# A change to a kernel

A Trainium2 kernel in raw Bass. Each change is traced through the code before it is run; then its result is given, and at the end why.

## The inputs

From the reference program:

~~~python
kernel_name = 'mk_adaln_d2_jaxref_r8_2eeb36'
~~~

The reference program's inputs, by name, type and shape:

~~~text
L0_attn_x: float32 [16, 512, 128]
L0_attn_Wq: float32 [128, 512]
L0_attn_Wk: float32 [128, 512]
L0_attn_Wv: float32 [128, 512]
L0_attn_Wout: float32 [512, 128]
L0_attn_bout: float32 [128]
L0_ffn_w_gate: float32 [128, 8]
L0_ffn_w_expert: float32 [128, 128]
L0_ffn_b_expert: float32 [128]
L0_c: float32 [16, 128]
L0_wmod: float32 [128, 768]
L1_attn_Wq: float32 [128, 128]
L1_attn_Wk: float32 [128, 128]
L1_attn_Wv: float32 [128, 128]
L1_attn_bias_table: float32 [255, 16]
L1_attn_ln_gamma: float32 [128]
L1_attn_ln_beta: float32 [128]
L1_ffn_w_router: float32 [128, 8]
L1_ffn_w_gating: float32 [128, 8]
L1_ffn_w_gate: float32 [8, 128, 512]
L1_ffn_w_up: float32 [8, 128, 512]
L1_ffn_w_down: float32 [8, 512, 128]
L1_c: float32 [16, 128]
L1_wmod: float32 [128, 768]
~~~

## The kernel

This version passes the check below. Parts that the changes do not touch are left out, as marked.

~~~python
import numpy as np
import concourse.bass as bass
from concourse import mybir
from concourse.alu_op_type import AluOpType as ALU
from contextlib import ExitStack
F32 = mybir.dt.float32
F32R = mybir.dt.float32r
I32 = mybir.dt.int32
ACT = mybir.ActivationFunctionType
X = mybir.AxisListType.X
B, S, D = 16, 512, 128
P = 128
NC = S // P
EPS = 1e-5
H0, DH0 = 8, 64
PAIRS = H0 // 2
E0, CAP = 8, 100
SCALE0 = DH0 ** -0.5
H1 = 16
DH1 = D // H1
G, HG = 4, 4
QR = HG * DH1
SCALE1 = D ** -0.5
TAB = 255
E1, FF = 8, 512
FC = FF // P
TEMP = 0.1
# ... lines 28 to 44 stand in the diff
            steps.append(("mt0", p + 1))
        steps.append(("pv0", p, NC - 1))
    return steps + [("z0", PAIRS - 1)]
def attention1_steps():
    steps = [("proj1", 0)] + [("max1", 0, k) for k in (0, 1)] + [("v1",)]
    steps += [("max1", 0, k) for k in (2, 3, 4)] + [("proj1", 1)]
    steps += [("max1", 0, k) for k in (5, 6, 7)] + [("tv",), ("mt1", 0)]
    for g in range(G):
        for jc in range(NC):
            steps.append(("sc1", g, jc, 0))
            if jc:
                steps.append(("pv1", g, jc - 1))
            if g + 1 < G:
                steps.append(("max1", g + 1, 2 * jc))
            steps.append(("sc1", g, jc, 1))
            if g + 1 < G:
                steps.append(("max1", g + 1, 2 * jc + 1))
            if jc == 1 and 0 < g < G - 1:
                steps.append(("nat", g - 1))
        if g + 2 < G:
            steps.append(("proj1", g + 2))
        if g + 1 < G:
            steps.append(("mt1", g + 1))
        steps.append(("pv1", g, NC - 1))
        if g == G - 1:
            steps.append(("nat", g - 1))
        steps.append(("d1", g))
    return steps + [("nat", G - 1)]
def mixture_steps():
    steps = []
    for n in range(NF + 2):
        if n < NF:
            steps.append(("gu", n))
        if n >= 2:
            steps.append(("down", n - 2))
    return steps
# ... lines 81 to 98 stand in the diff
        steps.append(s)
        steps += AFTER.get(s, [])
        for _ in range(CHUNKS.get(s, 0)):
# ... lines 102 to 108 stand in the diff
UNITS = {"gates": 1, "ht": 1, "v0": 1, "proj0": 1, "max0": 1, "mt0": 1, "sc0": 1, "z0": 1, "out0": 1,
         "gate0": 1, "pos": 1, "v1": 1, "tv": 1, "proj1": 1, "max1": 1, "mt1": 1, "sc1": 1, "d1": 1,
         "nat": 1, "route": 1, "gu": 1}
class Phase:
    def __init__(self, steps, a, f):
        self.steps, self.a, self.f = steps, a, f
        using = [s for s in steps if s[0] in UNITS]
        first = -len(using) % NU
        self.slot, self.before, last = {}, {}, [None] * NU
        for n, s in enumerate(using):
            u = (first + n) % NU
# ... lines 120 to 123 left out
class Signal:
    def __init__(self, sem, per, base=0):
        self.sem, self.per, self.base = sem, per, base
    def wait(self, eng, batch, n=0):
        assert -self.per <= n < self.per
        if isinstance(batch, int) and batch * self.per + n + 1 <= 0:
            return
        eng.wait_ge(self.sem, batch * self.per + (n + 1 + self.base))
class Chain:
    def __init__(self, sem, per):
        self.sem, self.per, self.n = sem, per, 0
    def start(self):
        self.n = 0
    def link(self, ins):
        self.n += 1
        ins.then_inc(self.sem, 1)
    def wait(self, eng, batch):
        eng.wait_ge(self.sem, batch * self.per + self.n)
    def end(self):
        assert self.n == self.per, (self.sem, self.n)
def build_program(nc, x, cT, wmod, wqkv0, wout0, bout0, wg0, we0, be0, wqk1, wv1T, table, t_last,
                  gamma, beta, wr1, wgu1, wd1, out):
    ctx = ExitStack()
    with ctx:
# ... lines 148 to 154 left out
        wo = sb("wo", [P, PAIRS, D])
# ... lines 156 to 159 left out
        w1 = sb("w1", [P, 2, 2, G, 3, QR], F32R)
# ... lines 161 to 165 left out
        wgu = sb("wgu", [P, E1, 2, FF])
# ... lines 167 to 182 left out
        gates = sb("gates", [P, 4, D])
# ... lines 184 to 188 left out
        nrm = sb("nrm", [P, NC, D])
# ... lines 190 to 192 left out
        xres = sb("xres", [P, NC, D])
# ... lines 194 to 196 left out
        PS = sb("PS", [P, 2, S])
        oT = sb("oT", [P, PAIRS, S])
        att = sb("att", [P, NC, D])
# ... lines 200 to 204 left out
        sc4 = sb("sc4", [P, 8, NC])
        cs = sb("cs", [P, NC, E0])
        oh = sb("oh", [P, NC, E0])
        tv = sb("tv", [P, D])
        ks = sb("ks", [96, S], F32R)
        rz1 = sb("rz1", [P, NC, HG])
        g1 = sb("g1", [P, D])
        fT = sb("fT", [P, 2, S], F32R)
        xf = sb("xf", [P, NC, D])
        gbf = sb("gbf", [P, D])
        cw = sb("cw", [P, NC, E1])
        hs = sb("hs", [P, 4, S])
        acc = sb("acc", [P, NC, D])
        ws = sb("ws", [P, 2, 2, 2, FF // 2], F32R)
        V1 = V[:, :, :].rearrange("p c (h m) -> p c h m", h=H1)
        X1 = [qk[:, i, 0, 0, :] for i in range(2)]
        K1 = [qk[:, i, 2:4, :, :].rearrange("p a b n -> p (a b) n") for i in range(2)]
        OT = [oT[:, 0:2, :].rearrange("p a n -> p (a n)")[:, 0:S + 2 * P],
              oT[:, 2:4, :].rearrange("p a n -> p (a n)")[:, 0:S + 2 * P]]
        rz0 = nrm[:, :, :].rearrange("p c d -> p (c d)")
        half = PS[:, 1, :].rearrange("p (k d) -> p k d", k=4)
        vt = PS[:, 0, :].rearrange("p (c d) -> p c d", c=NC)
        fn = acc
        fh = hs[:, 0, :]
        stage = Pt[:, :, :, :].rearrange("p a b n -> p (a b n)")
        raw0 = stage[:, 0:1536]
        rawm = stage[:, 1536:2560].rearrange("p (a b) -> p a b", a=8)
        raw1 = stage[:, 2560:2816].rearrange("p (a b) -> p a b", a=2)
        rawt = stage[0:H1, 2816:3200]
        craw = stage[:, 3200:3200 + 2 * B].rearrange("p (a b) -> p a b", a=2)
        cth = stage[:, 3232:3232 + 2 * B].rearrange("p (a b) -> p a b", a=2)
        t0 = stage[0:H1, 3264:3265]
        tabx = nc.dram_tensor("tabx", (H1, 384), F32).ap()
        ring = [ctx.enter_context(nc.psum_tensor(f"ring{u}", [P, 2, S], F32)) for u in range(NU)]
        O = ctx.enter_context(nc.psum_tensor("O", [P, S], F32))
# ... lines 240 to 244 left out
        s_ffn = sem("loaded_ffn")
# ... lines 246 to 260 left out
        proj0_ps = signal("proj0_ps", PAIRS)
        max0_ps = signal("max0_ps", 4 * PAIRS)
        mt0_ps = signal("mt0_ps", PAIRS)
        sc0_ps = signal("sc0_ps", NC * PAIRS)
        pv0_ps = signal("pv0_ps", NC * PAIRS)
        z0_ps = signal("z0_ps", PAIRS)
        out0_ps = signal("out0_ps", 1)
# ... lines 268 to 271 left out
        proj1_ps = signal("proj1_ps", G)
        max1_ps = signal("max1_ps", 8 * G)
        mt1_ps = signal("mt1_ps", G)
        sc1_ps = signal("sc1_ps", 2 * NC * G)
        pv1_ps = signal("pv1_ps", NC * G)
        d1_ps = signal("d1_ps", G)
        nat_ps = signal("nat_ps", G)
        route_ps = signal("route_ps", 1)
        gu_ps = signal("gu_ps", NF)
        down_ps = signal("down_ps", NF)
# ... lines 282 to 286 left out
        hi0_up = signal("hi0_up", 4 * PAIRS)
        m0_up = signal("m0_up", PAIRS)
        p0_up = signal("p0_up", NC * PAIRS)
        oc0_up = signal("oc0_up", PAIRS)
# ... lines 291 to 293 left out
        hi1_up = signal("hi1_up", 2 * G)
        m1_up = signal("m1_up", G)
        p1_up = signal("p1_up", 2 * NC * G)
        ot1_up = signal("ot1_up", 2 * G)
        er_up = signal("er_up", 2)
        wshi_up = signal("wshi_up", 2 * E1)
        th_up = signal("th_up", NF)
        gates_up = signal("gates_up", 1)
# ... lines 302 to 307 left out
        lo0_up = signal("lo0_up", 4 * PAIRS)
        max0_up = signal("max0_up", 4 * PAIRS)
        rz0_up = signal("rz0_up", PAIRS)
        o0_up = signal("o0_up", PAIRS)
        ga0_up = signal("ga0_up", 1)
# ... lines 313 to 315 left out
        y0_up = signal("y0_up", 1)
        lo1_up = signal("lo1_up", 2 * G)
        max1_up = signal("max1_up", 8 * G)
        att_up = signal("att_up", G)
# ... lines 320 to 322 left out
        hs_up = signal("hs_up", NF)
        acc_up = signal("acc_up", E1)
        fout_up = signal("fout_up", 1, 1)
        dve_a = Chain(sem("vector_a"), 25)
        dve_f = Chain(sem("vector_f"), NF + 20)
# ... lines 328 to 332 left out
        ps0_up = signal("ps0_up", 3 * PAIRS)
        ones1_up = signal("ones1_up", 1)
        vt_up = signal("vt_up", 1)
        km_up = signal("km_up", HG * G)
# ... lines 337 to 339 left out
        ws_up = signal("ws_up", 2 * E1)
        pool_a = Chain(sem("pool_a"), 2)
        hold_a = Chain(sem("pool_hold_a"), 8)
        hold_f = Chain(sem("pool_hold_f"), 1)
        x_in = signal("x_in", 16)
        dup0 = [[signal(f"dup0_{i}{h}", 32 * PAIRS // 2) for h in range(2)] for i in range(2)]
        stored = signal("stored", 16, 16)
        def freed_by(s):
            k = s[0]
            if k == "gates":
                return gates_up, 0
            if k == "ht":
                return {0: (hhi_up, 0), 1: (h32_up, 1), 2: (hhi_up, 1), 3: (hhif_up, 0)}[s[1]]
            if k == "v0":
                return v0_up, s[1]
            if k == "proj0":
                return lo0_up, 4 * s[1] + 3
            if k == "max0":
                return max0_up, 4 * s[1] + s[2]
            if k == "mt0":
                return m0_up, s[1]
            if k == "sc0":
                return p0_up, NC * s[1] + s[2]
            if k == "z0":
                return rz0_up, s[1]
            if k == "out0":
                return ga0_up, 0
            if k == "gate0":
                return y0_up, 0
            if k == "pos":
                return kept_up, 0
            if k == "v1":
                return v1_up, 0
            if k == "tv":
                return tv_up, 0
            if k == "proj1":
                return lo1_up, 2 * s[1] + 1
            if k == "max1":
                return max1_up, 8 * s[1] + s[2]
            if k == "mt1":
                return m1_up, s[1]
            if k == "sc1":
# ... lines 382 to 386 left out
            if k == "route":
# ... lines 388 to 391 left out
        def run(eng, parts, chains=()):
            def walk(phase):
                for c in chains:
                    c.start()
                for s in phase.steps:
                    if s[0] in parts:
                        parts[s[0]](phase, *s[1:])
            walk(first)
            with eng.Fori(1, B) as t:
                walk(Phase(LOOP_STEPS, t, t - 1))
            walk(last)
# ... lines 403 to 409 stand in the diff
        @block.sync
        def _(sp):
            xv = x.rearrange("b (c p) d -> b p c d", p=P)
            ov = out.rearrange("b (c p) d -> b p c d", p=P)
            sp.dma_start(xin[:, :, :], xv[0]).then_inc(x_in.sem, 16)
            sp.dma_start(craw, cT).then_inc(s_mod, 16)
            sp.dma_start(rawm.rearrange("p (l k) d -> p l k d", l=2)[:, :, 0:2, :],
                         wmod[:, :, 0:2, :]).then_inc(s_mod, 16)
            sp.dma_start(rawm.rearrange("p (l k) d -> p l k d", l=2)[:, :, 2:4, :],
                         wmod[:, :, 3:5, :]).then_inc(s_mod, 16)
# ... lines 420 to 432 left out
            sp.dma_start(wgu[:, :, :, :], wgu1).then_inc(s_ffn, 16)
            sp.dma_start(wd[:, :, :, :], wd1).then_inc(s_ffn, 16)
# ... lines 435 to 446 left out
            def proj0(ph, p):
                t, i = ph.a, p % 2
                for h in range(2):
                    r, o = (slice(0, 64), slice(64, 128)) if h == 0 else (slice(64, 128), slice(0, 64))
                    hi0_up.wait(sp, t, 4 * p + h)
                    sp.dma_start(as32(qk[0:64, i, 2, h, :]), as32(qk[r, i, 0, h, :])
                                 ).then_inc(dup0[i][h].sem, 16)
                    hi0_up.wait(sp, t, 4 * p + 2 + h)
                    sp.dma_start(as32(qk[o, i, 1, h, :]), as32(qk[r, i, 1, h, :])
                                 ).then_inc(dup0[i][h].sem, 16)
            def down(ph, n):
                if n == NF - 1:
                    fout_up.wait(sp, ph.f, 0)
                    sp.dma_start(ov[ph.f], acc[:, :, :]).then_inc(stored.sem, 16)
            run(sp, {"load": load, "proj0": proj0, "down": down})
            sp.wait_ge(stored.sem, 16 * (B + 1))
        @block.gpsimd
        def _(pool):
# ... lines 465 to 470 left out
            pool.affine_select(out=upper[:, :], in_=upper[:, :], compare_op=ALU.is_ge, fill=0.0,
                               base=0, pattern=[[1, P]], channel_multiplier=-1).then_inc(s_gconst, 1)
            for qd in range(3):
                for lo in (True, False):
                    mk = mask[QR * qd:QR * qd + QR, :]
                    pool.affine_select(out=mk, in_=mk, compare_op=ALU.is_ge, fill=0.0,
# ... lines 477 to 484 left out
            def hold(chain, batch):
                if chain.n or (chain is hold_a and not isinstance(batch, int)):
                    chain.wait(pool, batch)
                k = int(chain is hold_f)
                chain.link(pool.tensor_tensor(idle[0:1, k:k + 1], neghalf[0:1, 0:1], neghalf[0:1, 0:1],
                                              ALU.mult))
            def keep(ph):
                fout_up.wait(pool, ph.f, -1)
                hold(hold_f, ph.f)
                pool.tensor_copy(gbf[:, :], gates[:, 3, :]).then_inc(gbf_up.sem, 1)
                pool.tensor_copy(modf[:, :], modb[:, 6:8]).then_inc(gbf_up.sem, 1)
            def mod(ph):
# ... lines 497 to 502 left out
                hold(hold_a, ph.a)
# ... lines 504 to 506 left out
            def sel(ph):
                for i in range(2):
                    sc1_ps.wait(pool, ph.a, -9 if i == 0 else -1)
                    hold(hold_a, ph.a)
                    pool.tensor_copy(qk[0:96, i, 3, :, :], ident[0:96, 64:66].unsqueeze(2)
                                     .broadcast_to([96, 2, S])).then_inc(sel_up.sem, 1)
            def xp(ph):
                t = ph.a
                gates_up.wait(pool, t, 0)
# ... lines 516 to 519 left out
                pool.tensor_tensor(gbo[:, :], gates[:, 0, :], bo[:, :], ALU.mult).then_inc(pool_a.sem, 1)
                pool_a.n += 1
                pool_a.wait(pool, t)
                pool.tensor_tensor(xres[:, :, :], xin[:, :, :], gbo[:, :].unsqueeze(1).broadcast_to([P, NC, D]),
                                   ALU.add).then_inc(xp_up.sem, 1)
            def ln(ph, n):
# ... lines 526 to 528 left out
            def pv0(ph, p, jc):
                t = ph.a
                if jc == 0:
                    return
                p0_up.wait(pool, t, NC * p + jc)
                if jc == 1:
                    if p:
                        z0_ps.wait(pool, t, p - 1)
                    pool.tensor_tensor(PS[:, :, :], Pt[:, 0, :, :], Pt[:, 1, :, :], ALU.add
                                       ).then_inc(ps0_up.sem, 1)
                else:
                    ps0_up.wait(pool, t, 3 * p + jc - 2)
                    pool.tensor_tensor(PS[:, :, :], PS[:, :, :], Pt[:, jc, :, :], ALU.add
                                       ).then_inc(ps0_up.sem, 1)
            def out0(ph):
                out0_ps.wait(pool, ph.a)
                hold(hold_a, ph.a)
                pool.memset(V1[:, :, :, DH1:], 1.0).then_inc(ones1_up.sem, 1)
            def v1(ph):
                t = ph.a
                v1_up.wait(pool, t)
                pool.tensor_tensor(vt.rearrange("p c (h m) -> p c h m", h=H1), V1[:, :, :, 0:DH1],
                                   t254[:, :, :].unsqueeze(1).broadcast_to([P, NC, H1, DH1]),
                                   ALU.mult).then_inc(vt_up.sem, 1)
            def tv_step(ph):
                t = ph.a
                pool.tensor_tensor(g1[:, :], gates[:, 2, :], gam[:, :], ALU.mult).then_inc(g1_up.sem, 1)
                pool.tensor_tensor(gbo[:, :], gates[:, 2, :], bet[:, :], ALU.mult).then_inc(pool_a.sem, 1)
                pool_a.n += 1
                pool_a.wait(pool, t)
                nrm_up.wait(pool, t, 2)
                pool.tensor_tensor(xres[:, :, :], xres[:, :, :],
                                   gbo[:, :].unsqueeze(1).broadcast_to([P, NC, D]), ALU.add
                                   ).then_inc(xb_up.sem, 1)
            def proj1(ph, g):
                t = ph.a
                lo1_up.wait(pool, t, 2 * g + 1)
                hold(hold_a, ph.a)
                for h in range(HG):
                    pool.tensor_scalar(K1[g % 2][0:96, h, :], as32(ks[:, :]), mask[:, h:h + 1], 1.0,
                                       ALU.mult, ALU.mult).then_inc(km_up.sem, 1)
# ... lines 570 to 581 stand in the diff
                pool.tensor_copy(K1[i][96:128, :, :],
                                 ident[96:128, 96:96 + HG].unsqueeze(2).broadcast_to([32, HG, S])
# ... lines 584 to 590 stand in the diff
            act.wait_ge(s_mod, 80)
            act.activation(cth, craw, TANH, scale=0.5).then_inc(s_th, 1)
            def ht(ph, l):
                t = ph.a
                u = unit(ph, "ht", l)
                if l == 3:
                    htf_ps.wait(act, ph.f)
                    gbf_up.wait(act, ph.f, 1)
                    s, c = modf[:, 0:1], modf[:, 1:2]
                    act.activation(fh, u[:, 0, :], ID, bias=s, scale=c).then_inc(h32f_up.sem, 1)
                    act.activation(fT[:, 0, :], u[:, 0, :], ID, bias=s, scale=c).then_inc(hhif_up.sem, 1)
# ... lines 602 to 610 left out
            def v0(ph, i):
# ... lines 612 to 614 left out
                act.activation(V[:, 2 * i:2 * i + 2, :], unit(ph, "v0", i)[:, :, :], COPY).then_inc(v0_up.sem, 1)
            def proj0(ph, p):
                proj0_ps.wait(act, ph.a, p)
                u, i = unit(ph, "proj0", p), p % 2
# ... lines 619 to 622 left out
            def mt0(ph, p):
                mt0_ps.wait(act, ph.a, p)
                u = unit(ph, "mt0", p)
                act.activation(qk[64:66, p % 2, 2, :, :], u[0:2, 0, :].unsqueeze(1).broadcast_to([2, 2, S]),
                               COPY).then_inc(m0_up.sem, 1)
            def sc0(ph, p, jc):
                t = ph.a
                sc0_ps.wait(act, t, NC * p + jc)
                if p == 0:
                    pv1_ps.wait(act, t, -1)
                else:
                    pv0_ps.wait(act, t, NC * (p - 1) + jc)
                    ps0_up.wait(act, t, 3 * (p - 1) + max(jc - 1, 0))
                act.activation(Pt[:, jc, :, :], unit(ph, "sc0", p, jc)[:, :, :], EXP,
                               scale=SCALE0).then_inc(p0_up.sem, 1)
            def z0(ph, p):
                pv0_ps.wait(act, ph.a, NC * p + NC - 1)
                nat_ps.wait(act, ph.a, -1)
                act.activation(oT[:, p, :], O[:, :], COPY).then_inc(oc0_up.sem, 1)
            def gate0(ph):
                d0_up.wait(act, ph.a)
                act.activation(sm2[:, :, 0, :], sm[:, :, 0, :], EXP).then_inc(e0_up.sem, 1)
            def v1(ph):
                v1_ps.wait(act, ph.a)
                u = unit(ph, "v1")
                act.activation(V1[:, :, :, 0:DH1], u[:, 0, :].rearrange("p (c h m) -> p c h m", c=NC, h=H1),
                               COPY).then_inc(v1_up.sem, 1)
            def tv_step(ph):
                tv_ps.wait(act, ph.a)
                act.activation(tv[:, :], unit(ph, "tv")[:, 0, 0:D], COPY).then_inc(tv_up.sem, 1)
            def proj1(ph, g):
                t = ph.a
                proj1_ps.wait(act, t, g)
                u = unit(ph, "proj1", g)
# ... lines 657 to 660 left out
            def mt1(ph, g):
                mt1_ps.wait(act, ph.a, g)
                act.activation(X1[g % 2][96:100, :], unit(ph, "mt1", g)[0:4, 0, :], COPY).then_inc(m1_up.sem, 1)
            def sc1(ph, g, jc, hp):
                t, n = ph.of("sc1", g, jc, hp), 2 * (NC * g + jc) + hp
                sc1_ps.wait(act, t, n)
                if n >= 4:
                    pv1_ps.wait(act, t, (n - 4) // 2)
                act.activation(Pt[:, n % 4, :, :], unit(ph, "sc1", g, jc, hp)[:, :, :], EXP,
                               scale=SCALE1).then_inc(p1_up.sem, 1)
            def d1(ph, g):
                t = ph.of("d1", g)
                pv1_ps.wait(act, t, NC * g + NC - 1)
# ... lines 674 to 689 stand in the diff
                if n >= 4:
# ... lines 691 to 698 stand in the diff
                    gu_ps.wait(act, f, m - 3)
# ... lines 700 to 706 stand in the diff
            dve.memset(ones[:, :], 1.0).then_inc(s_const, 1)
            dve.memset(acc[:, :, :], 0.0).then_inc(fout_up.sem, 1)
            for i in range(2):
                dve.memset(as32(qk[:, i, :, :, :]), 0.0).then_inc(s_sel, 1)
            dve.wait_ge(s_th, 1)
            dve.scalar_tensor_tensor(cth, cth, 1.0, craw, ALU.add, ALU.mult).then_inc(s_silu, 1)
            dve.wait_ge(s_silu, 1)
            dve.tensor_scalar(sT[:, :, :], cth, 0.5, None, ALU.mult).then_inc(s_silu, 1)
            dve.wait_ge(s_wq, 16)
            dve.tensor_copy(w0[:, 0, :], raw0).then_inc(s_wsp, 1)
            dve.wait_ge(s_wsp, 1)
            dve.tensor_tensor(w0[:, 1, :], raw0, as32(w0[:, 0, :]), ALU.subtract).then_inc(s_wsp, 1)
            dve.wait_ge(s_w1, 16)
            for k in range(2):
                r = raw1[:, k, :].rearrange("p (g m) -> p g m", g=G).unsqueeze(2).broadcast_to([P, G, 3, QR])
                dve.tensor_copy(w1[:, 0, k, :, :, :], r).then_inc(s_wsp, 1)
                dve.wait_ge(s_wsp, 3 + 2 * k)
                dve.tensor_tensor(w1[:, 1, k, :, :, :], r, as32(w1[:, 0, k, :, :, :]), ALU.subtract
# ... lines 725 to 728 left out
            dve.tensor_scalar(modc[:, 1::2, :], mp[:, 1::2, :], 1.0, None, ALU.add).then_inc(s_modc, 1)
            dve.wait_ge(s_tabx, 16)
            dve.tensor_copy(t0, rawt[:, P:P + 1]).then_inc(s_init, 1)
            dve.wait_ge(s_init, 1)
            dve.tensor_scalar(rawt[:, P:P + TAB], rawt[:, P:P + TAB], t0, None, ALU.subtract).then_inc(s_tab, 1)
            dve.wait_ge(s_small, 160)
            dve.tensor_copy(t254[:, :, :], tlast[:, :].unsqueeze(2).broadcast_to([P, H1, DH1])).then_inc(s_init, 1)
            A = dve_a
            def gates_step(ph):
                t = ph.a
                gates_ps.wait(dve, t)
                xb_up.wait(dve, t, -1)
                gbf_up.wait(dve, t, -1)
                gp = unit(ph, "gates")[:, 0, :].rearrange("p (k d) -> p k d", k=4)
                A.link(dve.tensor_scalar(half, gp, 0.0, 0.5, ALU.is_ge, ALU.subtract))
                A.wait(dve, t)
                A.link(dve.scalar_tensor_tensor(gates[:, :, :], half, 4.0, gp, ALU.mult, ALU.mult))
                A.wait(dve, t)
                dve.scalar_tensor_tensor(gates[:, :, :], gates[:, :, :], 0.5, half, ALU.max,
                                         ALU.mult).then_inc(gates_up.sem, 1)
            def ln(ph, n):
                if n < 3:
                    t, A, up = ph.a, dve_a, ve_up
                else:
                    t, A, up = ph.f, dve_f, vef_up
                if n == 0:
                    x_in.wait(dve, t, 15)
                src = (xin, xres, xres, att, xf)[n]
                for c in range(NC):
                    i = dve.bn_stats(st[:, c, :], src[:, c, :])
                A.link(i)
                A.wait(dve, t)
                dve.tensor_copy(ve[0:1, 0:1], st[0:1, 0, 0:1])
                for c in range(NC):
                    i = dve.bn_aggr(mv[:, c, :], st[:, c, :])
                A.link(i)
                A.wait(dve, t)
                dve.tensor_scalar(ve[:, :], mv[:, :, 1], EPS, None, ALU.add).then_inc(up.sem, 1)
            def lnb(ph, n):
                src, to = (xin, xres, xres, att, xf)[n], nrm if n < 3 else fn
                t, back, done = (ph.a, rstd_up, nrm_up) if n < 3 else (ph.f, rstdf_up, nrmf_up)
                back.wait(dve, t, n % 3)
                for c in range(NC):
                    i = dve.tensor_scalar(to[:, c, :], src[:, c, :], mv[:, c, 0:1], rstd[:, c:c + 1],
                                          ALU.subtract, ALU.mult)
                i.then_inc(done.sem, 1)
            def ht(ph, l):
# ... lines 776 to 778 left out
                if l == 3:
                    hhif_up.wait(dve, ph.f)
                    dve.tensor_tensor(fT[:, 1, :], fh, as32(fT[:, 0, :]), ALU.subtract).then_inc(hlof_up.sem, 1)
                    return
                hhi_up.wait(dve, t, l // 2)
                dve.tensor_tensor(hT[:, 1, :], h32[:, :], as32(hT[:, 0, :]), ALU.subtract
                                  ).then_inc(hlo_up.sem, 1)
            def proj0(ph, p):
                t, i = ph.a, p % 2
                u = unit(ph, "proj0", p)
                for h in range(2):
                    r, o = (slice(0, 64), slice(64, 128)) if h == 0 else (slice(64, 128), slice(0, 64))
                    hi0_up.wait(dve, t, 4 * p + h)
                    dve.tensor_tensor(qk[o, i, 0, h, :], u[r, 0, :], as32(qk[r, i, 0, h, :]), ALU.subtract
                                      ).then_inc(lo0_up.sem, 1)
                for h in range(2):
# ... lines 795 to 798 left out
                    dve.tensor_tensor(qk[0:64, i, 3, h, :], u[r, 1, :], as32(qk[r, i, 1, h, :]), ALU.subtract
                                      ).then_inc(lo0_up.sem, 1)
            def max0(ph, p, k):
                t = ph.a
                h, half = k // 2, k % 2
                max0_ps.wait(dve, t, 4 * p + k)
                dve.tensor_reduce(nm0[:, p % 2, 2 * half:2 * half + 2, h], unit(ph, "max0", p, k)[:, :, :], X,
                                  ALU.max, negate=True).then_inc(max0_up.sem, 1)
            def z0(ph, p):
                t = ph.a
                z0_ps.wait(dve, t, p)
                if p:
                    o0_up.wait(dve, t, p - 1)
                dve.reciprocal(rz0, unit(ph, "z0", p)[:, 0, :]).then_inc(rz0_up.sem, 1)
                rz0_up.wait(dve, t, p)
                oc0_up.wait(dve, t, p)
                dve.tensor_tensor(oT[:, p, :], oT[:, p, :], rz0, ALU.mult
                                  ).then_inc(o0_up.sem, 1)
            def wide(g):
                return g.unsqueeze(1).broadcast_to([P, NC, D])
            def out0(ph):
                t = ph.a
                out0_ps.wait(dve, t)
                y = unit(ph, "out0")[:, 0, :].rearrange("p (c d) -> p c d", c=NC)
                dve.tensor_tensor(nrm[:, :, :], y, wide(gates[:, 0, :]), ALU.mult).then_inc(ga0_up.sem, 1)
                ga0_up.wait(dve, t)
                xp_up.wait(dve, t)
                A.link(dve.tensor_tensor(xres[:, :, :], xres[:, :, :], nrm[:, :, :], ALU.add))
                A.wait(dve, t)
            def w8(ap):
                return ap.unsqueeze(2).broadcast_to([P, NC, E0])
            def gate0(ph):
                t = ph.a
                gate0_ps.wait(dve, t)
                lg = unit(ph, "gate0")[:, 0, 0:NC * E0].rearrange("p (c e) -> p c e", c=NC)
                A.link(dve.tensor_reduce(sc4[:, 0, :], lg, X, ALU.max))
                A.wait(dve, t)
                dve.tensor_tensor(sm[:, :, 0, :], lg, w8(sc4[:, 0, :]), ALU.subtract).then_inc(d0_up.sem, 1)
                d0_up.wait(dve, t)
                A.link(dve.scalar_tensor_tensor(sm3[:, :, :], sm[:, :, 0, :], 0.0,
                                                rev[:, :].unsqueeze(1).broadcast_to([P, NC, E0]),
                                                ALU.is_equal, ALU.mult))
                A.wait(dve, t)
                A.link(dve.tensor_reduce(sc4[:, 1, :], sm3[:, :, :], X, ALU.max))
                A.wait(dve, t)
                A.link(dve.tensor_tensor(oh[:, :, :], sm3[:, :, :], w8(sc4[:, 1, :]), ALU.is_equal))
                A.wait(dve, t)
                for c in range(1, NC):
                    i = dve.tensor_tensor(cs[:, c, :], cs[:, c - 1, :], oh[:, c - 1, :], ALU.add)
                    if c < NC - 1:
# ... lines 849 to 854 stand in the diff
                A.link(dve.reciprocal(sc4[:, 3, :], sc4[:, 2, :]))
            def pos(ph):
                t = ph.a
                pos_ps.wait(dve, t)
                ps = unit(ph, "pos")[:, 0, 0:NC * E0].rearrange("p (c e) -> p c e", c=NC)
                dve.scalar_tensor_tensor(sm3[:, :, :], ps, float(CAP), oh[:, :, :], ALU.is_le, ALU.mult
                                         ).then_inc(kept_up.sem, 1)
                A.link(dve.tensor_tensor(cs[:, 0, :], cs[:, NC - 1, :], oh[:, NC - 1, :], ALU.add))
                kept_up.wait(dve, t)
                A.link(dve.tensor_reduce(sc4[:, 4, :], sm3[:, :, :], X, ALU.add))
# ... lines 865 to 877 stand in the diff
                u = unit(ph, "proj1", g)
                hi1_up.wait(dve, t, 2 * g)
                dve.tensor_tensor(X1[g % 2][32:64, :], u[32:64, 0, :], as32(X1[g % 2][32:64, :]), ALU.subtract
                                  ).then_inc(lo1_up.sem, 1)
                hi1_up.wait(dve, t, 2 * g + 1)
                dve.tensor_tensor(ks[64:96, :], u[64:96, 1, :], as32(ks[64:96, :]), ALU.subtract
                                  ).then_inc(lo1_up.sem, 1)
            def max1(ph, g, k):
                t = ph.a
                h, half = k // 2, k % 2
                max1_ps.wait(dve, t, 8 * g + k)
                dve.tensor_reduce(nm1[:, g % 2, 2 * half:2 * half + 2, h], unit(ph, "max1", g, k)[:, :, :], X,
                                  ALU.max, negate=True).then_inc(max1_up.sem, 1)
            def nat(ph, g):
# ... lines 892 to 894 left out
                u = unit(ph, "nat", g)
                o = u[:, 0, :].rearrange("p (c q m) -> p c q m", c=NC, q=HG)
                d = u[:, 1, 0:2 * P].rearrange("p (c q m) -> p c q m", c=2, q=HG)
                a = att[:, :, QR * g:QR * g + QR].rearrange("p c (q m) -> p c q m", q=HG)
                C.link(dve.reciprocal(rz1[:, :, :], o[:, :, :, DH1]))
                C.wait(dve, t)
                C.link(dve.tensor_tensor(a, o[:, :, :, 0:DH1],
                                         rz1[:, :, :].unsqueeze(3).broadcast_to([P, NC, HG, DH1]), ALU.mult))
                C.wait(dve, t)
                dve.tensor_tensor(a[:, 0:2], a[:, 0:2], d[:, :, :, 0:DH1], ALU.add).then_inc(att_up.sem, 1)
                if g == G - 3:
                    C.end()
            def post1(ph):
                f = ph.f
                tv_up.wait(dve, f)
                att_up.wait(dve, f, G - 1)
                dve_f.link(dve.tensor_tensor(att[:, :, :], att[:, :, :], wide(tv[:, :]), ALU.add))
                dve_f.wait(dve, f)
                ln(ph, 3)
            def norm1(ph):
                f, A = ph.f, dve_f
                stored.wait(dve, f, -1)
                lnb(ph, 3)
                nrmf_up.wait(dve, f, 0)
                g1_up.wait(dve, f)
                A.link(dve.tensor_tensor(fn[:, :, :], fn[:, :, :], wide(g1[:, :]), ALU.mult))
                A.wait(dve, f)
                xb_up.wait(dve, f)
                dve.tensor_tensor(xf[:, :, :], fn[:, :, :], xres[:, :, :], ALU.add).then_inc(xf_up.sem, 1)
                xf_up.wait(dve, f)
            def route(ph):
                t, A = ph.f, dve_f
                route_ps.wait(dve, t)
                lg = unit(ph, "route")[:, 0, 0:NC * 2 * E1].rearrange("p (c k e) -> p (c k) e", c=NC, k=2)
                d = sm[:, :, :, :].rearrange("p c k e -> p (c k) e")
                A.link(dve.tensor_reduce(sc4[:, 0:2, :].rearrange("p a c -> p (a c)"), lg, X, ALU.max))
                A.wait(dve, t)
                dve.tensor_tensor(d, lg, sc4[:, 0:2, :].rearrange("p a c -> p (a c)").unsqueeze(2)
                                  .broadcast_to([P, 2 * NC, E1]), ALU.subtract).then_inc(rt_up.sem, 1)
                er_up.wait(dve, t, 1)
                s2 = sc4[:, 2:4, :].rearrange("p a c -> p (a c)")
                A.link(dve.tensor_reduce(s2, sm2[:, :, :, :].rearrange("p c k e -> p (c k) e"), X, ALU.add))
                A.link(dve.tensor_tensor(sm3[:, :, :], sm2[:, :, 0, :], sm2[:, :, 1, :], ALU.mult))
                A.wait(dve, t)
                A.link(dve.reciprocal(s2, s2))
                A.wait(dve, t)
                s2v = s2.rearrange("p (c k) -> p c k", k=2)
                A.link(dve.tensor_tensor(sc4[:, 4, :], s2v[:, :, 0], s2v[:, :, 1], ALU.mult))
                A.wait(dve, t)
                A.link(dve.tensor_tensor(sm3[:, :, :], sm3[:, :, :], w8(sc4[:, 4, :]), ALU.mult))
                A.wait(dve, t)
                A.link(dve.tensor_reduce(sc4[:, 5, :], sm3[:, :, :], X, ALU.add))
                A.wait(dve, t)
                A.link(dve.tensor_scalar(sc4[:, 5, :], sc4[:, 5, :], 1e-9, None, ALU.add))
                A.wait(dve, t)
                A.link(dve.reciprocal(sc4[:, 6, :], sc4[:, 5, :]))
                A.wait(dve, t)
                dve.tensor_tensor(cw[:, :, :], sm3[:, :, :], w8(sc4[:, 6, :]), ALU.mult).then_inc(cw_up.sem, 1)
            def gu(ph, n):
                f = ph.f
                u = unit(ph, "gu", n)
                s = hs[:, n % 4, :]
                th_up.wait(dve, f, n)
                dve_f.link(dve.scalar_tensor_tensor(s, s, 1.0, u[:, 0, :], ALU.add, ALU.mult))
                dve_f.wait(dve, f)
                dve.scalar_tensor_tensor(s, s, 0.5, u[:, 1, :], ALU.mult, ALU.mult).then_inc(hs_up.sem, 1)
            def down(ph, n):
# ... lines 962 to 970 left out
                for c in range(NC):
                    if e == 0:
                        i = dve.tensor_scalar(acc[:, c, :], Y[:, c, :], cw[:, c, e:e + 1], None, ALU.mult)
                    else:
                        i = dve.scalar_tensor_tensor(acc[:, c, :], Y[:, c, :], cw[:, c, e:e + 1], acc[:, c, :],
                                                     ALU.mult, ALU.add)
                i.then_inc(acc_up.sem, 1)
                if e == E1 - 1:
                    acc_up.wait(dve, f, e)
                    dve_f.link(dve.tensor_tensor(acc[:, :, :], acc[:, :, :], wide(gbf[:, :]), ALU.mult))
                    dve_f.wait(dve, f)
                    dve.tensor_tensor(acc[:, :, :], acc[:, :, :], xf[:, :, :], ALU.add).then_inc(fout_up.sem, 1)
                    dve_f.end()
            run(dve, {"gates": gates_step, "ln": ln, "lnb": lnb, "norm1": norm1, "ht": ht, "proj0": proj0, "max0": max0, "z0": z0,
                      "out0": out0, "gate0": gate0, "pos": pos, "proj1": proj1, "max1": max1, "nat": nat,
                      "post1": post1, "route": route, "gu": gu, "down": down}, [dve_a, dve_f])
        @block.tensor
        def _(pe):
# ... lines 989 to 1017 left out
            def gates_step(ph):
                t = ph.a
                u = claim(ph, "gates")
# ... lines 1021 to 1025 left out
            def ht(ph, l):
                u = claim(ph, "ht", l)
# ... lines 1028 to 1031 left out
                src, up = (nrm, ht_ps) if l < 3 else (fn, htf_ps)
# ... lines 1033 to 1035 left out
            def v0(ph, i2):
                t = ph.a
                u = claim(ph, "v0", i2)
# ... lines 1039 to 1044 left out
            def proj0(ph, p):
                t = ph.a
                u = claim(ph, "proj0", p)
# ... lines 1048 to 1052 left out
            def max0(ph, p, k):
                t, b = ph.a, p % 2
                u = claim(ph, "max0", p, k)
                h, half = k // 2, k % 2
                lo0_up.wait(pe, t, 4 * p + h)
                dup0[b][h].wait(pe, t, 32 * (p // 2) + 31)
                for j in range(2):
                    c = 2 * half + j
                    i = mm(u[:, j, :], qk[:, b, 0, h, c * P:(c + 1) * P], qk[:, b, 1, h, :])
                i.then_inc(max0_ps.sem, 1)
            def mt0(ph, p):
                u = claim(ph, "mt0", p)
# ... lines 1065 to 1068 left out
            def sc0(ph, p, jc):
                t, b = ph.a, p % 2
                u = claim(ph, "sc0", p, jc)
# ... lines 1072 to 1080 left out
            def pv0(ph, p, jc):
                t = ph.a
                p0_up.wait(pe, t, NC * p + jc)
                if p == 0:
                    v0_up.wait(pe, t, jc // 2)
                    if jc == 0:
                        ot1_up.wait(pe, t, -2)
                if jc == 0 and p:
                    oc0_up.wait(pe, t, p - 1)
                for h in range(2):
                    i = mm(O[64 * h:64 * h + 64, :], V[:, jc, 128 * p + 64 * h:128 * p + 64 * h + 64],
                           Pt[:, jc, h, :], start=jc == 0, stop=jc == NC - 1)
                i.then_inc(pv0_ps.sem, 1)
            def z0(ph, p):
                t = ph.a
                u = claim(ph, "z0", p)
                ps0_up.wait(pe, t, 3 * p + 2)
                for h in range(2):
                    i = mm(u[64 * h:64 * h + 64, 0, :], ones[:, 0:64], PS[:, h, :])
                i.then_inc(z0_ps.sem, 1)
            def out0(ph):
                t = ph.a
                u = claim(ph, "out0")
                o0_up.wait(pe, t, PAIRS - 1)
                for c in range(NC):
                    for p in range(PAIRS):
                        i = mm(u[:, 0, c * P:(c + 1) * P], oT[:, p, c * P:(c + 1) * P], wo[:, p, :],
                               start=p == 0, stop=p == PAIRS - 1)
                i.then_inc(out0_ps.sem, 1)
            def gate0(ph):
                t = ph.a
                u = claim(ph, "gate0")
# ... lines 1113 to 1119 left out
            def pos(ph):
                t = ph.a
                u = claim(ph, "pos")
# ... lines 1123 to 1126 left out
            def v1(ph):
                u = claim(ph, "v1")
# ... lines 1129 to 1132 left out
            def tv_step(ph):
                u = claim(ph, "tv")
# ... lines 1135 to 1138 left out
            def proj1(ph, g):
                t = ph.a
                u = claim(ph, "proj1", g)
# ... lines 1142 to 1147 left out
            def max1(ph, g, k):
                t, b = ph.a, g % 2
                u = claim(ph, "max1", g, k)
                h, half = k // 2, k % 2
                lo1_up.wait(pe, t, 2 * g)
                km_up.wait(pe, t, HG * g + h)
                for j in range(2):
                    c = 2 * half + j
                    i = mm(u[:, j, :], X1[b][0:96, c * P:(c + 1) * P], K1[b][0:96, h, :])
                i.then_inc(max1_ps.sem, 1)
            def mt1(ph, g):
                u = claim(ph, "mt1", g)
# ... lines 1160 to 1163 left out
            def sc1(ph, g, jc, hp):
                t, b = ph.of("sc1", g, jc, hp), g % 2
                u = claim(ph, "sc1", g, jc, hp)
# ... lines 1167 to 1201 left out
            def route(ph):
                u = claim(ph, "route")
# ... lines 1204 to 1208 left out
            def gu(ph, n):
                f = ph.f
                u = claim(ph, "gu", n)
# ... lines 1212 to 1214 left out
                ws_up.wait(pe, f, n // 2)
                for k in range(2):
                    i = split3(u[:, k, :], ws[:, i2, 0, k, c0:c0 + P], ws[:, i2, 1, k, c0:c0 + P],
# ... lines 1218 to 1228 left out
            run(pe, {"gates": gates_step, "ht": ht, "v0": v0, "proj0": proj0, "max0": max0, "mt0": mt0,
                     "sc0": sc0, "pv0": pv0, "z0": z0, "out0": out0, "gate0": gate0, "pos": pos, "v1": v1,
                     "tv": tv_step, "proj1": proj1, "max1": max1, "mt1": mt1, "sc1": sc1, "pv1": pv1,
                     "d1": d1, "nat": nat, "route": route, "gu": gu, "down": down})
# ... lines 1233 to 1268 left out
~~~

## The check

Each version is built for the chip and then run in the instruction-level simulator with its race detector on. The run must end, and the outputs must be finite and agree with the reference within bounds. A version can fail by a data race, a semaphore race, a deadlock, NaN or inf, wrong values, a read of memory that it has not written, or a refusal by the build. The simulator fills memory that was never written with NaN and refuses most reads of bytes that still belong to an earlier tile. The race detector takes semaphore waits and drains, with what follows from them, as order. Queue order serves between TensorE's matmuls and transposes, except in the row-tile case below; on another engine it does not order a compute instruction's write after an earlier compute instruction's read, whatever the distance. It also counts as data races, when nothing orders them, two engines on one PSUM bank and 32-partition quadrant, reads included; two matmuls from different row tiles of one tiling mode into one bank and quadrant; and two Pool instructions in which different Q7 cores both read or both write the same 16 partitions, the cores being counted from each operand's start partition. A wait on an engine's compute instruction covers its earlier compute instructions. Most reads of SBUF or PSUM bytes last written under another tensor's name are refused, padding included.

## Change 1, to the kernel above

~~~diff
--- before.py
+++ after.py
@@ -28,17 +28,17 @@
 NU = 3
 NF = E1 * FC
 def attention0_steps():
-    steps = [("proj0", 0), ("v0", 0), ("v0", 1)] + [("max0", 0, k) for k in range(4)]
-    steps += [("mt0", 0), ("proj0", 1), ("gates",)]
+    steps = [("proj0", 0), ("v0", 0), ("max0", 0, 0), ("max0", 0, 1), ("v0", 1), ("max0", 0, 2),
+             ("max0", 0, 3), ("proj0", 1), ("mt0", 0)]
     for p in range(PAIRS):
         for jc in range(NC):
             steps.append(("sc0", p, jc))
             if p + 1 < PAIRS:
                 steps.append(("max0", p + 1, jc))
-            if jc == 0 and p:
-                steps.append(("z0", p - 1))
             if jc:
                 steps.append(("pv0", p, jc - 1))
+            if jc == 1 and p:
+                steps.append(("z0", p - 1))
         if p + 2 < PAIRS:
             steps.append(("proj0", p + 2))
         if p + 1 < PAIRS:
@@ -81,18 +81,19 @@
 ATTENTION1 = attention1_steps()
 CUT = ATTENTION1.index(("sc1", G - 1, 0, 1)) + 1
 A_STEPS = ([("load",), ("mod",), ("ln", 0), ("lnb", 0), ("ht", 0), ("sel",)] + attention0_steps()
-           + [("xp",), ("out0",), ("ln", 1), ("lnb", 1), ("ht", 1), ("gate0",), ("pos",),
+           + [("gates",), ("xp",), ("out0",), ("ln", 1), ("lnb", 1), ("ht", 1), ("gate0",), ("pos",),
               ("ln", 2), ("lnb", 2), ("ht", 2)]
            + ATTENTION1[:CUT])
 NORMS = [("post1",), ("norm1",), ("ln", 4), ("lnb", 4), ("ht", 3), ("route",)]
 F_STEPS = [("keep",)] + ATTENTION1[CUT:] + NORMS + mixture_steps()
 AFTER = {("load",): [("keep",)], ("lnb", 0): ATTENTION1[CUT:-4], ("ht", 0): ATTENTION1[-4:],
          ("max0", 1, 2): [("post1",)], ("pv0", 1, 0): [("norm1",)], ("pv0", 1, 2): [("ln", 4)],
-         ("pv0", 1, 3): [("lnb", 4)], ("z0", 1): [("ht", 3)], ("pv0", 2, 0): [("route",)]}
+         ("pv0", 1, 3): [("lnb", 4)], ("max0", 2, 0): [("ht", 3)], ("pv0", 2, 0): [("route",)]}
 CHUNKS = {("pv0", 2, 1): 1, ("mt0", 3): 1, ("pv0", 3, 0): 1, ("pv0", 3, 1): 1, ("pv0", 3, 2): 1, ("pv0", 3, 3): 2,
           ("z0", 3): 2, ("out0",): 1, ("ln", 1): 1, ("lnb", 1): 1, ("ht", 1): 1, ("gate0",): 1, ("pos",): 1,
-          ("ln", 2): 1, ("lnb", 2): 1, ("ht", 2): 1, ("proj1", 0): 1, ("mt1", 0): 1}
-CHUNKS.update({("sc1", g, jc, 1): 1 for g in range(G - 1) for jc in range(NC)})
+          ("ln", 2): 1, ("lnb", 2): 1, ("ht", 2): 1, ("proj1", 0): 1, ("max1", 0, 4): 1, ("mt1", 0): 1}
+CHUNKS.update({("max1", g, k): 1 for g in range(1, G) for k in (1, 3, 5, 7)})
+del CHUNKS[("max1", G - 1, 7)]
 def loop_steps():
     steps, rest = [], mixture_steps()
     for s in A_STEPS:
@@ -102,7 +103,10 @@
             steps.append(rest.pop(0))
             if rest[0][0] == "down":
                 steps.append(rest.pop(0))
-    return steps + rest
+        if s == ("max1", G - 1, 7):
+            steps += rest
+    assert not [s for s in rest if s[0] == "gu"]
+    return steps
 LOOP_STEPS = loop_steps()
 F_SET = set(F_STEPS)
 assert len(LOOP_STEPS) == len(A_STEPS) + len(F_STEPS)
@@ -403,7 +407,7 @@
         def unit(ph, *s):
             return ring[ph.slot[s]]
         def pieces(n):
-            return [m for m in ((0, 2) if n == 0 else (n + 2,)) if m % 2 == 0 and m < NF]
+            return [n + 2] if n and n % 2 == 0 and n + 2 < NF else []
         def as32(ap):
             return ap.bitcast(F32)
         block = ctx.enter_context(nc.Block())
@@ -570,12 +574,16 @@
             def post1(ph):
                 ln(ph, 3)
             def gu(ph, n):
-                f = ph.f
                 for m in pieces(n):
-                    e, q, i = m // 4, (m // 2) % 2, (m // 2) % 2
-                    wshi_up.wait(pool, f, m // 2)
-                    pool.tensor_tensor(ws[:, i, 1, :, :], wgu[:, e, :, q * 256:(q + 1) * 256],
-                                       as32(ws[:, i, 0, :, :]), ALU.subtract).then_inc(ws_up.sem, 1)
+                    lo_parts(ph.f, m)
+            def lo_parts(f, m):
+                e, q, i = m // 4, (m // 2) % 2, (m // 2) % 2
+                wshi_up.wait(pool, f, m // 2)
+                pool.tensor_tensor(ws[:, i, 1, :, :], wgu[:, e, :, q * 256:(q + 1) * 256],
+                                   as32(ws[:, i, 0, :, :]), ALU.subtract).then_inc(ws_up.sem, 1)
+            def norm1(ph):
+                for m in (0, 2):
+                    lo_parts(ph.f, m)
             pool.wait_ge(s_gconst, 21)
             for i in range(2):
                 pool.wait_ge(s_sel, i + 1)
@@ -584,7 +592,8 @@
                                  ).then_inc(s_gconst, 1)
             pool.wait_ge(s_gconst, 23)
             run(pool, {"keep": keep, "mod": mod, "sel": sel, "xp": xp, "ln": ln, "pv0": pv0, "out0": out0, "v1": v1,
-                       "tv": tv_step, "proj1": proj1, "post1": post1, "gu": gu}, [pool_a, hold_a, hold_f])
+                       "tv": tv_step, "proj1": proj1, "post1": post1, "norm1": norm1, "gu": gu},
+                [pool_a, hold_a, hold_f])
         @block.scalar
         def _(act):
             ID, EXP, TANH, COPY = ACT.Identity, ACT.Exp, ACT.Tanh, ACT.Copy
@@ -674,16 +683,16 @@
                 act.activation(OT[g % 2][:, 0:S], O[:, :], COPY).then_inc(ot1_up.sem, 1)
                 d1_ps.wait(act, t, g)
                 act.activation(OT[g % 2][:, S:S + 2 * P], unit(ph, "d1", g)[:, 0, 2 * P - 1::-1], COPY).then_inc(ot1_up.sem, 1)
+            def norm1(ph):
+                act.wait_ge(s_ffn, 32)
+                for m in (0, 2):
+                    hi_parts(ph.f, m)
             def route(ph):
                 rt_up.wait(act, ph.f)
                 act.activation(sm2[:, :, 0, :], sm[:, :, 0, :], EXP).then_inc(er_up.sem, 1)
                 act.activation(sm2[:, :, 1, :], sm[:, :, 1, :], EXP, scale=1.0 / TEMP).then_inc(er_up.sem, 1)
             def gu(ph, n):
                 f = ph.f
-                if n == 0:
-                    act.wait_ge(s_ffn, 32)
-                    for m in pieces(0):
-                        hi_parts(f, m)
                 gu_ps.wait(act, f, n)
                 if n == 0:
                     route_ps.wait(act, f)
@@ -691,8 +700,7 @@
                     down_ps.wait(act, f, n - 4)
                 act.activation(hs[:, n % 4, :], unit(ph, "gu", n)[:, 0, :], TANH, scale=0.5).then_inc(th_up.sem, 1)
                 for m in pieces(n):
-                    if n:
-                        hi_parts(f, m)
+                    hi_parts(f, m)
             def hi_parts(f, m):
                 e, q, i = m // 4, (m // 2) % 2, (m // 2) % 2
                 if m >= 4:
@@ -700,7 +708,7 @@
                     ws_up.wait(act, f, m // 2 - 1)
                 act.activation(ws[:, i, 0, :, :], wgu[:, e, :, q * 256:(q + 1) * 256], COPY
                                ).then_inc(wshi_up.sem, 1)
-            run(act, {"ht": ht, "v0": v0, "proj0": proj0, "mt0": mt0, "sc0": sc0, "z0": z0, "gate0": gate0, "v1": v1,
+            run(act, {"norm1": norm1, "ht": ht, "v0": v0, "proj0": proj0, "mt0": mt0, "sc0": sc0, "z0": z0, "gate0": gate0, "v1": v1,
                       "tv": tv_step, "proj1": proj1, "mt1": mt1, "sc1": sc1, "d1": d1, "route": route, "gu": gu})
         @block.vector
         def _(dve):
@@ -849,6 +857,8 @@
                         A.link(i)
                         A.wait(dve, t)
                 i.then_inc(cs_up.sem, 1)
+                y = unit(ph, "gate0")[:, 1, :].rearrange("p (c d) -> p c d", c=NC)
+                dve.tensor_tensor(nrm[:, :, :], y, wide(gates[:, 1, :]), ALU.mult).then_inc(y0_up.sem, 1)
                 e0_up.wait(dve, t)
                 A.link(dve.tensor_reduce(sc4[:, 2, :], sm2[:, :, 0, :], X, ALU.add))
                 A.wait(dve, t)
@@ -865,13 +875,11 @@
                 A.wait(dve, t)
                 A.link(dve.tensor_tensor(sc4[:, 5, :], sc4[:, 4, :], sc4[:, 3, :], ALU.mult))
                 A.wait(dve, t)
-                y = unit(ph, "gate0")[:, 1, :].rearrange("p (c d) -> p c d", c=NC)
-                for c in range(NC):
-                    i = dve.scalar_tensor_tensor(nrm[:, c, :], y[:, c, :], sc4[:, 5, c:c + 1], gates[:, 1, :],
-                                                 ALU.mult, ALU.mult)
-                i.then_inc(y0_up.sem, 1)
                 y0_up.wait(dve, t)
-                A.link(dve.tensor_tensor(xres[:, :, :], xres[:, :, :], nrm[:, :, :], ALU.add))
+                for c in range(NC):
+                    i = dve.scalar_tensor_tensor(xres[:, c, :], nrm[:, c, :], sc4[:, 5, c:c + 1], xres[:, c, :],
+                                                 ALU.mult, ALU.add)
+                A.link(i)
                 A.wait(dve, t)
             def proj1(ph, g):
                 t = ph.a
~~~

### Trace

1. Hunks, in order.
 - `attention0_steps`: v0 and max0 interleaved, `proj0(1)` before `mt0(0)`, gates removed, z0(p-1) now after pv0(p,0) (ring slots, `PS`, `O`).
 - `A_STEPS`: gates placed before xp. `AFTER`: ht(3) hung on max0(2,0) instead of z0(1). `CHUNKS`: gu chunks moved.
 - `loop_steps`: remaining steps emitted after max1(3,7).
 - `pieces`: m=0 and m=2 removed. Pool and Activation gain `norm1`, which writes `ws` and increments `ws_up`, `wshi_up`.
 - Vector `gate0` now writes `nrm` from gate0 bank 1 and increments `y0_up`. `pos` updates `xres` in place.

2. Chunk count. pv0(2,1), mt0(3), pv0(3,0..2) give 5; pv0(3,3) and z0(3) give 4, so 9. The nine entries from out0 through ht(2) give 18. proj1(0), max1(0,4), mt1(0) give 21. Odd-k max1 for g=1..3 gives 12, less the deleted (3,7): 11, so 32 = NF. After gu(31), down(29) is popped and down(30), down(31) remain; `steps += rest` appends them once, since max1(3,7) at g=2, jc=3 lies before CUT. The assert sees no gu. The list length is kept.

3. `ws` pieces. norm1 covers m=0,2; gu(2) gives m=4, and gu(28) gives m=30. That is 16 pieces = 2*E1, in order. Does the early write to `ws` for m=0 overtake the last batch's readers? Activation's gu(31) of the previous batch executed `gu_ps.wait(act, f, n)` for n=31, so PE's gu reads are over. Pool waits `wshi_up` before the low half, which carries that order. Closed.

4. Vector chain counts. dve_a: gates 2, three ln 6, out0 1, gate0 4+2+2, pos 4, nat(0) and nat(1) 4, total 25. One link in pos is replaced by one link. Closed.

5. `nrm` in gate0: PE ht(1) reads `nrm`. PE gate0 comes after it, matmuls complete in program order, and Vector waits `gate0_ps`. The new read of bank 1 depends on which matmul increments `gate0_ps`; those lines are left out. `y0_up.wait` precedes the read of `nrm` in pos, `sc4[:, 5, :]` is covered by `A.wait`, and the in-place xres step is followed by `A.wait` before ln(2). Freeing the gate0 slot at `y0_up` also covers the earlier reads of `lg`.

6. Gates moved. `half` lies in `PS[:, 1, :]`. PE z0(3) reads PS, and Vector z0(3) does `z0_ps.wait(dve, t, p)` before gates, so that write is ordered. Pool's next write to PS follows its xp, which waits `gates_up`. Next question: out0 on Vector reads `gates[:, 0, :]` after only `out0_ps.wait(dve, t)`. PE out0 waits `o0_up` for p=3, which is before gates, and its slot predecessor in the first phase is sc0(3,3) (then z0(3), gates, out0), freed by `p0_up`. Nothing printed orders Vector's last gates write before this read; `xp_up.wait` stands after it. The Trainium skill's Vector engine page says the drain between Vector instructions does not make a same-engine read-after-write safe. This is a possible race; how the detector judges Vector read-after-write in queue order is not stated for this case.

7. Where does max0(2,0) stand? The loop emits `("max0", p + 1, jc)`, so it is in p=1, jc=0. The new p=1 sequence is: sc0(1,0), max0(2,0), ht(3), sc0(1,1), max0(2,1), pv0(1,0), norm1, z0(0), sc0(1,2), max0(2,2), pv0(1,1), sc0(1,3), max0(2,3), pv0(1,2), ln(4), proj0(3), mt0(2), pv0(1,3), lnb(4). Thus ht(3) precedes norm1, ln(4) and lnb(4). The old anchor z0(1) was in p=2, jc=0, after pv0(1,3) and lnb(4).

8. Consequence in the first loop trip, t=1, f=0. Vector at ht(3) executes `hhif_up.wait(dve, ph.f)`, which needs Activation's fT activation. Activation first executes `htf_ps.wait(act, ph.f)`, which needs PE's ht(3). PE's ht(3) has source `fn`, the result of lnb(4) on Vector, which increments `nrmf_up` at index 1. PE's wait lines there are left out, but the input is produced only by Vector steps behind Vector's own wait. If PE waits for lnb(4), the circle is Vector ht(3) → Activation ht(3) → PE ht(3) → Vector lnb(4) → Vector ht(3). No other engine increments `nrmf_up`. If PE did not wait, the transpose would take `acc` bytes from before the norm.

9. Could post1's ln(3) or some previous count satisfy PE? `nrmf_up` gets one count in norm1 (index 0) and one in lnb(4) (index 1) per batch; at f=0 neither has occurred when Vector stops at ht(3). Either index leaves PE waiting. The circle does not open.

10. Remaining places. z0(p-1) after pv0(p,0): pv0(p,0) on PE waits `oc0_up` for p-1, and Activation produces that in z0(p-1), after sc0(p,1). sc0(p,1) on PE precedes pv0(p,0), and Activation's z0 waits only `pv0_ps` for pair p-1 and `nat_ps`. Pool's jc=1 add waits `z0_ps` for p-1, and PE's z0(p-1) follows pv0(p,0) with nothing from that add needed. No circle there.

11. Weighing. The ht(3) placement stops Vector, Activation and PE in the first loop trip on every schedule, given that PE waits for its normalized source. The unordered gates read in step 6 occurs earlier, in batch 0, but rests on how Vector queue order is judged for a read after a write. The unseen gate0 line is a lesser risk. The forecast is a hang in the loop's first trip.

Verdict before the run: it deadlocks (chance of passing: 4 in 100).

### Result

The version failed with a data race.

~~~text
RaceCondition: Single-core race (core 0)
READ(gates) without proper synchronization with prior op WRITE(gates) which is DVE instruction #75, but this READ is only synchronized with DVE instructions through #74.
Prior Instruction I-1849 : DVE TensorScalarPtr wait:S[vector_a]>=4 out=[dt.float32@gates_set:[[512, 128], [1, 512]]] in=[dt.float32@gates_set:[[512, 128], [1, 512]], 0.5, dt.float32@PS_set+512:[[1024, 128], [1, 512]]] op0=AluOpType.max reverse0=False op1=AluOpType.mult reverse1=False apply_transpose=False is_tensor_scalar_addr=False is_scalar_tensor_tensor=True is_tensor_tensor_scan=False negate_second_output=False  update:S[gates_up]++1
Current Instruction I-1851 : DVE TensorTensor wait:S[out0_ps]>=1 out=[dt.float32@nrm_set:[[512, 128], [1, 512]]] in=[dt.float32@ring0_set:[[1024, 128], [1, 512]], dt.float32@gates_set:[[512, 128], [0, 4], [1, 128]]] op=AluOpType.mult  update:S[ga0_up]++1
~~~

## Trying a fix

Step 6 found it: I-1851, Vector's `out0`, waits only `out0_ps` and reads `gates`, whose writer I-1849 is DVE #75 against coverage through #74. A `gates_up` wait is missing. Step 8's circle and two circles through `z0`, denied by step 10, are mended too.

~~~diff
--- before.py
+++ after.py
@@ -36,8 +36,8 @@
             if p + 1 < PAIRS:
                 steps.append(("max0", p + 1, jc))
+            if jc == 1 and p:
+                steps.append(("z0", p - 1))
             if jc:
                 steps.append(("pv0", p, jc - 1))
-            if jc == 1 and p:
-                steps.append(("z0", p - 1))
         if p + 2 < PAIRS:
             steps.append(("proj0", p + 2))
@@ -89,5 +89,5 @@
 AFTER = {("load",): [("keep",)], ("lnb", 0): ATTENTION1[CUT:-4], ("ht", 0): ATTENTION1[-4:],
          ("max0", 1, 2): [("post1",)], ("pv0", 1, 0): [("norm1",)], ("pv0", 1, 2): [("ln", 4)],
-         ("pv0", 1, 3): [("lnb", 4)], ("max0", 2, 0): [("ht", 3)], ("pv0", 2, 0): [("route",)]}
+         ("pv0", 1, 3): [("lnb", 4)], ("max0", 3, 0): [("ht", 3)], ("pv0", 2, 0): [("route",)]}
 CHUNKS = {("pv0", 2, 1): 1, ("mt0", 3): 1, ("pv0", 3, 0): 1, ("pv0", 3, 1): 1, ("pv0", 3, 2): 1, ("pv0", 3, 3): 2,
           ("z0", 3): 2, ("out0",): 1, ("ln", 1): 1, ("lnb", 1): 1, ("ht", 1): 1, ("gate0",): 1, ("pos",): 1,
@@ -828,4 +828,5 @@
                 t = ph.a
                 out0_ps.wait(dve, t)
+                gates_up.wait(dve, t)
                 y = unit(ph, "out0")[:, 0, :].rearrange("p (c d) -> p c d", c=NC)
                 dve.tensor_tensor(nrm[:, :, :], y, wide(gates[:, 0, :]), ALU.mult).then_inc(ga0_up.sem, 1)
~~~

The wait covers #75. `max0(3,0)` puts `ht(3)` after `lnb(4)`. With `z0` ahead of `pv0(p,0)`, Activation supplies `oc0_up` before `route` and before the `gu` chunk, both of which need TensorE past `pv0(p,0)`. Chain counts stay 25 and 32 chunks remain. The chief risk is the left-out `gate0` matmuls: `gate0_ps` may not cover bank 1. Ring order and left-out waits weigh less. Chance of passing: 77 in 100.

The patched version passed the check.

The run confirms the patched version as a whole, not on a chip. The `gates_up` wait cures the reported race with the order that was missing and no more. No run tested the two schedule hunks alone. Step 8's circle rests on a guess at TensorE's left-out wait, though the text before the patch states it as found. Part of the change is given up: `pv0(p,0)` no longer precedes `z0(p-1)`.

## Why change 1 failed

The check takes semaphore waits and drains, with what follows from them, as order, and between two compute instructions of one engine queue order alone serves only for TensorE's matmuls and transposes, the row-tile case apart. Before the change, gates preceded the pair loop, so Vector waits such as `rz0_up.wait(dve, t, p)` covered the write.

On a chip, the Trainium skill's Vector engine page calls a same-engine read-after-write unsafe, but its stale copy concerned the writer's tail; this read takes the first 128 of 512 columns, so harm is unsettled.

The trace in hindsight. Step 6 found the exact pair, but step 11 ranked it below the hang because it "rests on how Vector queue order is judged for a read after a write". The check settles that, so step 6's "not stated for this case" is false. The missing order was certain, and it lies in batch 0, before the loop trip of the supposed hang.

Steps 7 to 9 place `ht(3)` correctly, ahead of `ln(4)` and `lnb(4)`. That is a likely second fault (not run alone), a hang if TensorE waits for `nrmf_up`. The patched version hangs it on `("max0", 3, 0)`, which falls after `lnb(4)`.

Step 10's "No circle there" weighs the z0 move without the steps hung between. `route` and the third `gu` chunk follow `pv0(2,0)` and `pv0(3,0)`. Activation reaches them before `z0(1)` and `z0(2)`, whose `oc0_up` TensorE needs for those same `pv0` steps. These are likely hangs too, which the race hid. The counts in steps 2 and 4, 32 chunks and 25 links, recount correctly.

To carry over. When a schedule change brings a step closer behind the step that writes its operand on the same engine, other than TensorE, look for a wait that covers that write: a wait on the write itself or on something ordered after it. The waits that used to cover it may now stand before the write or after the read. Rank a missing order in the first batch above a hang in a later trip. When a step moves behind one that waits for it, trace each engine's order again with every step that is hung between the two.
